# A change to a kernel

A Trainium2 kernel in raw Bass. Each change is traced through the code before it is run; then its result is given, and at the end why.

## The inputs

From the reference program:

~~~python
kernel_name = 'mk_gnn_ffn_d1_gnn_r8_f9ee32'
~~~

The reference program's inputs, by name, type and shape:

~~~text
x: float32 [6250, 256]
src: int32 [200000]
dst: int32 [200000]
edge_type_16: int32 [200000]
L0_gnn_relvectors: float32 [16, 256]
L0_gnn_w_ih: float32 [768, 256]
L0_gnn_w_hh: float32 [768, 256]
L0_gnn_b_ih: float32 [768]
L0_gnn_b_hh: float32 [768]
L0_ffn_Wg: float32 [256, 8]
L0_ffn_bg: float32 [8]
L0_ffn_W1: float32 [8, 256, 512]
L0_ffn_b1: float32 [8, 512]
L0_ffn_W2: float32 [8, 512, 256]
L0_ffn_b2: float32 [8, 256]
~~~

## The kernel

This version passes the check below. Parts that the changes do not touch are left out, as marked.

~~~python
from contextlib import ExitStack
from math import ceil, floor, sqrt
import numpy as np
import concourse.bass as bass
from concourse import mybir
F32 = mybir.dt.float32
BF16 = mybir.dt.bfloat16
F16 = mybir.dt.float16
F32R = mybir.dt.float32r
I32 = mybir.dt.int32
I16 = mybir.dt.int16
U8 = mybir.dt.uint8
# ... lines 13 to 17 left out
N, D, E, R = 6250, 256, 200000, 16
# ... lines 19 to 53 left out
SUB = 125
# ... lines 55 to 57 left out
LN_J = 8
# ... lines 59 to 76 left out
WJOBS = 16
# ... lines 78 to 118 left out
def plan():
# ... lines 120 to 141 left out
    order, begin, h, left = [], [], WJOBS, list(range(TILES))
# ... lines 143 to 184 left out
        before = out[-1][-1] if out else None
# ... lines 186 to 200 left out
def stage_of(h, offset):
    return [i for i in range(TILES) if BEGIN[i] + offset == h]
# ... lines 203 to 244 left out
def gnn_ffn_kernel(nc, x, src, dst, etype, rel, w_ih, w_hh, b_ih, b_hh, Wg, bg, W1, b1, W2, b2,
# ... lines 246 to 250 left out
    with ExitStack() as ctx:
# ... lines 252 to 271 left out
        bias = sb("bias", [128, 44])
        half_rz = sb("half_rz", [128, 4])
        b1c = bias[:, 0:32].rearrange("p (e s) -> p e s", e=NE)
        bihc = bias[:, 32:38]
        bhhc = bias[:, 38:44]
        wmax = sb("wmax", [128, WJOBS])
# ... lines 278 to 299 left out
        mv = sb("mv", [128, 2, LN_J, 2])
        var = sb("var", [128, 2, LN_J])
        std = sb("std", [128, 2, LN_J])
        rstd = sb("rstd", [128, 2, LN_J])
        nmr = sb("nmr", [128, 2, LN_J])
# ... lines 305 to 363 left out
        x1 = sb("x1", [SUB, 2, D])
        xrow = sb("xrow", [SUB, 2, 2, D + 1])
# ... lines 366 to 369 left out
        scores = sb("scores", [SUB, 2, NE])
        top = sb("top", [SUB, 2, 8])
        topi = sb("topi", [SUB, 2, 8], U32)
        topf = sb("topf", [SUB, 2, 8])
        m12 = sb("m12", [SUB, 2, 2, NE])
        mask = sb("mask", [SUB, 2, NE], F16)
        pos = sb("pos", [SUB, 2, NE])
        prod = sb("prod", [SUB, 2, 2, NE])
        slot_f = sb("slot_f", [SUB, 4])
        slots = sb("slots", [SUB, 2, 4], I32)
        with ExitStack() as keys:
            slo_i = keys.enter_context(nc.sbuf_tensor("slo_i", [128, HEAD * GC], I16))
        lone = sb("lone", [128, ROWS_IN, 2 * 2 * 128], F16)
        cone = sb("cone", [128, ROWS_IN, 2 * 2 * IOTA], F16)
        wone = sb("wone", [128, 2, SC, AWX], F16)
        tone = sb("tone", [128, 2, FULL], F16)
        slo = sb("slo", [128, HEAD * GC], F16)
        acc = sb("acc", [128, KT, ACOLS])
        with ExitStack() as early:
            to_slots = early.enter_context(nc.sbuf_tensor("to_slots", [GMAX, len(WIDTHS), 128], F32))
        s_h = sb("s_h", [128, D], F32R)
        s_l = sb("s_l", [128, D], F32R)
        mergem = sb("mergem", [128, MERGE], F32R)
        wih_h = sb("wih_h", [128, KT, 3 * D], F32R)
        wih_l = sb("wih_l", [128, KT, 3 * D], F32R)
        whh_h = sb("whh_h", [128, KT, 3 * D], F32R)
        whh_l = sb("whh_l", [128, KT, 3 * D], F32R)
        pads = c_cols[:, NCOL + NROWC:].rearrange("p (j q) -> p j q", j=2)
        nat_i = nat[:, :, :, :].bitcast(I32)
        comb = src_t[:, 0:HEAD * GC].bitcast(F16)
        rel_raw, rel_rest = cone[0:R, 0, 0:2 * D].bitcast(F32), cone[0:R, 1, 0:2 * D].bitcast(F32)
        P = [ctx.enter_context(nc.psum_tensor(f"P{b}", [128, 512], F32)) for b in range(8)]
        names = """
            s_const s_ones s_pads s_wnat s_weights s_rel s_ln_var s_ln_std s_ln_coef s_ln_h s_part1 s_rest1 s_natf
            s_viol s_violb s_natd s_base s_based s_tr s_dst_out s_tr_out s_flag s_bias s_zero s_small s_init
            s_head
            idx_ready onehots counts_done cts_ready agg_done acc_added
# ... lines 407 to 413 stand in the diff
            tx_done xh_ready xl_ready w1_ready l1_done gelu_done g_high g_low l2_done y_out firsts_ready
            dve_chain late_chain
        """.split()
        (s_const, s_ones, s_pads, s_wnat, s_weights, s_rel, s_ln_var, s_ln_std, s_ln_coef, s_ln_h, s_part1, s_rest1, s_natf,
         s_viol, s_violb, s_natd, s_base, s_based, s_tr, s_dst_out, s_tr_out, s_flag, s_bias, s_zero, s_small, s_init,
         s_head,
         idx_ready, onehots, counts_done, cts_ready, agg_done, acc_added,
# ... lines 421 to 427 stand in the diff
         tx_done, xh_ready, xl_ready, w1_ready, l1_done, gelu_done, g_high, g_low, l2_done, y_out, firsts_ready,
         dve_chain, late_chain) = [sem(n) for n in names]
        s_nat = [sem(f"s_nat{n}") for n in range(3)]
        s_xc = [sem(f"s_xc{c}") for c in range(XB)]
        s_hst = [sem(f"s_hst{c}") for c in range(LN_CH + 1)]
        gathered = [sem(f"gathered{r}") for r in range(RING_G)]
        scattered = [sem(f"scattered{n}") for n in range(2)]
        x_in = [sem(f"x_in{n}") for n in range(XR)]
        y_added = [sem(f"y_added{n}") for n in range(2)]
        def table_whole(eng):
            for c in range(LN_CH + 1):
                eng.wait_ge(s_hst[c], 16)
        def types_of(buf, k):
            return buf[:, k, 0:SC * R].rearrange("p (s r) -> p s r", r=R)
        def types_full(buf, k, j):
            return buf[:, k, j * R:j * R + 128]
        def chunk_pairs(buf, row, size):
            return buf[:, (HEAD - 1 - row) % ROWS_IN, 0:4 * size].rearrange("p (m i t) -> p m i t", m=2, t=2)
        def chunk_rows(c):
            return (128, LN_J) if c < LN_CH else (LN_REST, 1)
        def paths(eng, fast, general):
            eng.wait_ge(s_flag, 1)
            bad = eng.value_load(flag[0:1, 0:1], min_val=0, max_val=4 * RT * GC * 128)
            with eng.If(bad < 1):
                fast()
            with eng.Else():
                general()
            eng.end_ifs()
        def zone_batches():
            at = 0
            for first, end, k, aw, size in ZONES:
                n = (end - first) * GC // (k * size)
                yield first, end, k, aw, size, slice(at, at + n)
                at += n
        def in_tail(t):
            return RING0 + (T * t) % LIVE
        def pass1_at(h):
            return h - 3 if 3 <= h <= WJOBS + 2 else None
        block = ctx.enter_context(nc.Block())
        @block.sync
        def _(sp):
# ... lines 469 to 503 left out
                sp.dma_start(bgb[:, j * NE:(j + 1) * NE], bg.rearrange("(a e) -> a e", a=1).to_broadcast([128, NE])).then_inc(s_weights, 16)
            for to, a in ((tri, c_half[:, 2 * IOTA:2 * IOTA + 256]), (rowc, c_cols[:, NCOL:NCOL + NROWC])):
                sp.dma_start(to[:, :], a).then_inc(s_weights, 16)
            for c in range(LN_CH + 1):
                sp.wait_ge(s_rest1, c + 1)
                if c + XB <= LN_CH:
                    load_chunk(c + XB)
                if c < LN_CH:
                    rows_ = h_dram[c * LN_J * 128:(c + 1) * LN_J * 128, :].rearrange("(j p) q -> p j q", p=128)
                    sp.dma_start(rows_, hs[:, c * LN_J:(c + 1) * LN_J, :]).then_inc(s_hst[c], 16)
                else:
                    sp.dma_start(h_dram[128 * LN_ROWS:N, :], hs[0:LN_REST, HI - 1, :]).then_inc(s_hst[c], 16)
            sp.wait_ge(s_base, 1)
            sp.dma_start(base_dram.rearrange("(r p c) -> p r c", r=RT, p=128), place[:, :, :]).then_inc(s_based, 16)
            sp.wait_ge(s_based, 16)
            for first, end, k, aw, size, c in zone_batches():
                zone = base_dram[GC * first:GC * end].rearrange("(c g k) -> g c k", g=size, k=k)
                sp.dma_start(group_i[0:size, c].unsqueeze(2), zone[:, :, 0:1], allow_slow_non_contiguous=True).then_inc(s_groups, 16)
            tail = base_dram.rearrange("(n k) -> n k", k=GC)[HEAD:GROUPS, 0:1]
            sp.dma_start(base_i[0:1, :], tail.rearrange("n k -> k n"), allow_slow_non_contiguous=True).then_inc(s_groups, 16)
            table_whole(sp)
            sp.dma_start(xs_dram[NE * RS:NE * RS + TB, :].rearrange("(j p) q -> p j q", p=128),
                         pads).then_inc(s_init, 16)
            for e in range(NE):
                sp.dma_start(xs_dram[e * RS:e * RS + TB, :].rearrange("(j p) q -> p j q", p=128), pads).then_inc(s_init, 16)
            def node_rows(t, i):
                return t[T * ORDER[i]:T * ORDER[i] + T, :].rearrange("(j p) d -> p j d", p=SUB)
            def load_raw(job):
                e = job % NE
                if job < NE:
                    sp.dma_start(raw[:, :].rearrange("p (k h) -> p k h", k=KT),
                                 W1[e].rearrange("(k p) h -> p k h", p=128)).then_inc(raw_loaded, 16)
                else:
                    sp.dma_start(raw[:, :].rearrange("p (s d) -> p s d", s=HS),
                                 W2[e].rearrange("(s p) d -> p s d", p=128)).then_inc(raw_loaded, 16)
            sp.dma_start(h_in[:, :, :], node_rows(h_dram, 0)).then_inc(h_loaded, 16)
            sp.dma_start(x1[:, :, :], node_rows(x, 0)).then_inc(x_loaded, 16)
            for job in range(WJOBS):
                if job:
                    sp.wait_ge(w_maxed, job)
                load_raw(job)
            for i in range(TILES):
                if i + 1 < TILES:
                    sp.wait_ge(h_trans, i + 1)
                    sp.dma_start(h_in[:, :, :], node_rows(h_dram, i + 1)).then_inc(h_loaded, 16)
                job = i - 1
                if job == 0:
                    sp.wait_ge(w_maxed, WJOBS)
                    load_raw(0)
                if i == FREE_TILE:
                    sp.wait_ge(head_free, 1)
                    sp.wait_ge(w_stored, 16 * WJOBS)
                    for e in range(NE):
                        sp.dma_start(w_all[:, e, :], w_dram[e]).then_inc(w_loaded, 16)
                sp.wait_ge(x1_ready, i + 1)
                sp.dma_start(node_rows(out, i), x1[:, :, :]).then_inc(x_stored, 16)
                if 0 <= job < WJOBS:
                    sp.wait_ge(w_low, job + 1)
                    half = (job // NE) * 2 * WCH
                    sp.dma_start(w_dram[job % NE][:, half:half + 2 * WCH],
                                 parts[:, :, :].rearrange("p a n -> p (a n)")).then_inc(w_stored, 16)
                    if job + 1 < WJOBS:
                        load_raw(job + 1)
                if i + 1 < TILES:
                    sp.wait_ge(x2n_ready, i + 1)
                    sp.wait_ge(x_stored, 16 * (i + 1))
                    sp.dma_start(x1[:, :, :], node_rows(x, i + 1)).then_inc(x_loaded, 16)
            sp.wait_ge(tab_ready, 1)
            for n in range(2):
                sp.wait_ge(scattered[n], 64 * ((TILES + 1 - n) // 2))
            sp.wait_ge(s_init, 16 * (NE + 1))
            sp.wait_ge(x_stored, 16 * TILES)
            for b in range(BLOCKS):
                if b >= XR:
                    sp.wait_ge(y_added[b % 2], 32 * ((b - XR) // 2 + 1))
                at = sp.value_load(tab[0:1, b:b + 1], min_val=0, max_val=NE * RS)
                sp.dma_start(xrows[:, b % XR, :, :], xs_dram[ds(at, TB), :].rearrange("(j p) q -> p j q", p=128)).then_inc(x_in[b % XR], 16)
                if b == 1:
                    sp.dma_start(b2bc[:, :, :].rearrange("p e d -> p (e d)"),
                                 b2.rearrange("e d -> (e d)").rearrange("(a n) -> a n", a=1).to_broadcast([128, NE * D])).then_inc(late_loaded, 16)
            for n in range(2):
                sp.wait_ge(y_added[n], 32 * ((BLOCKS + 1 - n) // 2))
        @block.gpsimd
        def _(pool):
            nc.gpsimd.memset(acc[:, :, :], 0.0).then_inc(s_zero, 1)
            nc.gpsimd.memset(ones[:, :], 1.0).then_inc(s_ones, 1)
            for c in range(2):
                pool.wait_ge(s_nat[c + 1], 16 * 3)
                nc.gpsimd.tensor_copy(nat[:, c + 1, :, :], nat_i[:, c + 1, :, :]).then_inc(s_natf, 1)
            pool.wait_ge(s_tr, 3 * RT + 6)
# ... lines 594 to 603 left out
            def scatter(i):
                pool.wait_ge(slots_ready, i + 1)
                for c in range(2):
                    for j in range(2):
                        nc.gpsimd.indirect_dma_start(
                            out=xs_dram, out_offset=bass.IndirectOffsetOnAxis(ap=slots[:, i % 2, c * 2 + j:c * 2 + j + 1], axis=0),
                            in_=xrow[:, i % 2, j, :], in_offset=None).then_inc(scattered[i % 2], 16)
# ... lines 611 to 651 left out
        def _(act):
# ... lines 653 to 663 left out
            def roots(c):
                np_, nj = chunk_rows(c)
                act.wait_ge(s_ln_var, c + 1)
                nc.scalar.activation(std[0:np_, c % 2, 0:nj], var[0:np_, c % 2, 0:nj], ACT.Sqrt, scale=DOWN * DOWN).then_inc(s_ln_std, 1)
            roots(0)
            for c in range(LN_CH + 1):
                np_, nj = chunk_rows(c)
                act.wait_ge(s_ln_coef, c + 1)
                for j in range(nj):
                    ins = nc.scalar.activation(xc[0:np_, c % XB, j, :], xc[0:np_, c % XB, j, :], ACT.Identity,
                                               bias=nmr[0:np_, c % 2, j:j + 1], scale=rstd[0:np_, c % 2, j:j + 1])
# ... lines 675 to 702 left out
                                         bank[:, 0:HIS * aw].rearrange("p (h w) -> p h w", w=aw), ACT.Copy).then_inc(a_moved, 1)
                else:
                    nc.scalar.activation(amat[:, b % 2, :, s * aw:(s + n) * aw].rearrange("p h (g w) -> p h g w", w=aw),
                                         bank[:, 0:n * HIS * aw].rearrange("p (g h w) -> p h g w", g=n, w=aw), ACT.Copy).then_inc(a_moved, n)
            def high_sums(b):
                act.wait_ge(a_cons, b + 1)
                if b:
                    act.wait_ge(a_merged, b)
                used = BATCHED[b][1] * BATCHED[b][2]
                nc.scalar.activation(s_h[0:used, :], P[1 + 3 * (b % 2)][0:used, 0:D], ACT.Copy).then_inc(a_high, 1)
            def copy_hT(i):
                act.wait_ge(h_trans, i + 1)
                if i:
                    act.wait_ge(gru_ready, i)
                nc.scalar.activation(h_h[:, :, :].rearrange("p k t -> p (k t)"), P[6][:, 0:KT * T], ACT.Copy, scale=DOWN).then_inc(hT_ready, 1)
            def bias_hn(i):
                act.wait_ge(hn_done, i + 1)
                if i:
                    act.wait_ge(gru_trans, i)
                for m in range(KT):
                    ins = nc.scalar.activation(oT[:, m, :], P[7][:, m * T:(m + 1) * T], ACT.Identity, bias=bhhc[:, 4 + m:5 + m])
                ins.then_inc(hn_ready, 1)
            def gate_r(i):
                act.wait_ge(r_done, i + 1)
                for m in range(KT):
                    ins = nc.scalar.activation(rT[:, m, :], P[6][:, m * T:(m + 1) * T], ACT.Tanh, bias=half_rz[:, m:m + 1], scale=0.5)
                ins.then_inc(r_ready, 1)
            def gate_z(i):
                act.wait_ge(z_done, i + 1)
                for m in range(KT):
                    ins = nc.scalar.activation(zT[:, m, :], P[6][:, m * T:(m + 1) * T], ACT.Tanh, bias=half_rz[:, 2 + m:3 + m], scale=0.5)
                ins.then_inc(z_ready, 1)
            def gate_n(i):
                act.wait_ge(pre_n, i + 1)
                for m in range(KT):
                    ins = nc.scalar.activation(rT[:, m, :], oT[:, m, :], ACT.Tanh, bias=bihc[:, 4 + m:5 + m])
                ins.then_inc(n_ready, 1)
# ... lines 740 to 745 stand in the diff
            def high_weights(job):
                if job == 0:
                    act.wait_ge(w_scales, 1)
                act.wait_ge(raw_loaded, 16 * (WJOBS + job + 1))
                if job:
                    act.wait_ge(w_stored, 16 * job)
                nc.scalar.activation(parts[:, 0, :], raw[:, :], ACT.Copy, scale=(s1_up, s2_up)[job // NE]).then_inc(w_high, 1)
            def fast():
                act.wait_ge(s_small, 1)
                move_counts(0)
                for h in range(ENDS):
# ... lines 757 to 763 stand in the diff
                    bursts = bursts_of(h)
                    for g in bursts[0] if bursts else []:
                        move_group(g)
                    for i in stage_of(h, 0):
                        copy_hT(i)
                    for i in stage_of(h, 2):
                        gate_r(i)
                        if 1 <= i <= WJOBS:
                            high_weights(i - 1)
                    for i in stage_of(h, 4):
                        gate_z(i)
                        gate_n(i)
# ... lines 776 to 781 stand in the diff
            def general():
                act.wait_ge(s_small, 1)
                for b in range(BANDS):
                    with act.Fori(0, STEPS * BW) as v:
                        act.wait_ge(g_counts, v + (b * (STEPS * BW) + 1))
                        nc.scalar.activation(cts[:, :], P[0][:, 256:256 + STEP_G * WIN], ACT.Copy).then_inc(g_cts, 1)
                    for i in range(b * BT, b * BT + BT):
                        copy_hT(i)
                        bias_hn(i)
                        gate_r(i)
                        if 1 <= i <= WJOBS:
                            high_weights(i - 1)
# ... lines 794 to 799 stand in the diff
                act.wait_ge(tx_done, b + 1)
                if b >= 2:
                    act.wait_ge(l1_done, 2 * (b - 1))
                nc.scalar.activation(xh[:, b % 2, :, :].rearrange("p k t -> p (k t)"), P[5][:, :], ACT.Copy).then_inc(xh_ready, 1)
            def gelu(b):
                if b >= 2:
                    act.wait_ge(l2_done, b - 1)
                for q in range(2):
                    p = 2 * b + q
                    act.wait_ge(l1_done, p + 1)
                    for s in (2 * q, 2 * q + 1):
                        ins = nc.scalar.activation(gT[:, b % 2, s, :], P[2 + p % 3][:, (s % 2) * TB:(s % 2 + 1) * TB], ACT.Gelu,
                                                   bias=b1cur[:, b % 2, s:s + 1], scale=z_down)
                    ins.then_inc(gelu_done, 1)
                    act.wait_ge(gelu_done, p + 1)
                    nc.scalar.activation(gh[:, b % 2, 2 * q:2 * q + 2, :], gT[:, b % 2, 2 * q:2 * q + 2, :], ACT.Copy,
                                         scale=g_up).then_inc(g_high, 1)
            high_rows(0)
            high_rows(1)
            gelu(0)
            for b in range(BLOCKS):
                if b + 2 < BLOCKS:
                    high_rows(b + 2)
                if b + 1 < BLOCKS:
                    gelu(b + 1)
        @block.vector
        def _(dve):
            count = [0]
            def link(ins):
                count[0] += 1
                ins.then_inc(dve_chain, 1)
                dve.wait_ge(dve_chain, count[0])
            nc.vector.memset(zero[:, :], 0.0)
            nc.vector.memset(tone[:, :, SC * R:FULL], 0.0)
            nc.vector.memset(onetype[:, :, SC * R:FULL], 0.0)
            link(nc.vector.memset(rels[:, :, :], 0.0))
            nc.vector.memset(nat[:, 1:3, RT - 1, :], 0.0)
            nc.vector.memset(nat_i[:, 0, RT - 1, :], -1).then_inc(s_pads, 1)
            nc.vector.memset(hs[96:128, HI - 1, :], 0.0).then_inc(s_head, 1)
            def statistics(c):
# ... lines 840 to 845 left out
                for j in range(nj):
                    ins = nc.vector.bn_aggr(mv[0:np_, b, j, :], st[0:np_, j, :])
                link(ins)
                nc.vector.tensor_scalar_add(var[0:np_, b, 0:nj], mv[0:np_, b, 0:nj, 1], EPS).then_inc(s_ln_var, 1)
            def coefficients(c):
# ... lines 851 to 855 left out
                link(nc.vector.reciprocal(rstd[0:np_, b, 0:nj], std[0:np_, b, 0:nj]))
                nc.vector.scalar_tensor_tensor(nmr[0:np_, b, 0:nj], mv[0:np_, b, 0:nj, 0], -1.0, rstd[0:np_, b, 0:nj],
                                               ALU.mult, ALU.mult).then_inc(s_ln_coef, 1)
                dve.wait_ge(s_ln_coef, c + 1)
            def rest(c):
# ... lines 861 to 863 left out
                nc.vector.tensor_tensor(at[:, :, D:PD], xc[0:np_, c % XB, 0:nj, :], at[:, :, 0:D], ALU.subtract).then_inc(s_rest1, 1)
# ... lines 865 to 873 left out
            def first_targets():
                link(nc.vector.tensor_scalar(tmin[:, :], nat[:, 0, RT - 1, :], 0.0, BIG, ALU.is_lt, ALU.mult))
# ... lines 876 to 878 left out
            def bases():
# ... lines 880 to 883 left out
                link(nc.vector.tensor_tensor(max2[:, :, :], max2[:, :, :], is_two.unsqueeze(2).to_broadcast([128, RT, 2]), ALU.mult))
                link(nc.vector.tensor_tensor(max4[:, :], max4[:, :], is_four, ALU.mult))
# ... lines 886 to 888 left out
                link(nc.vector.tensor_tensor(base4[:, :, :], base4[:, :, :], each(w_less), ALU.subtract))
# ... lines 890 to 898 left out
                link(nc.vector.tensor_tensor(lap[:, :, :], lap[:, :, :], each(lap_row), ALU.mult))
                link(nc.vector.tensor_tensor(lap[:, :, :], base4[:, :, :], lap[:, :, :], ALU.subtract))
# ... lines 901 to 905 left out
                link(nc.vector.tensor_scalar(base_, base_, ok[:, 0:1], None, ALU.mult))
                nc.vector.tensor_tensor(chunks, chunks, base_.unsqueeze(2).to_broadcast([128, RT * GC, CH]), ALU.subtract).then_inc(s_natd, 1)
# ... lines 908 to 913 left out
            def small_weights():
                dve.wait_ge(s_rel, 16)
                link(nc.vector.tensor_scalar(rel_rest, rel_raw, UP, None, ALU.mult))
                for part in range(PARTS):
                    link(nc.vector.tensor_copy(rels[0:R, part, :], rel_rest))
                    if part + 1 < PARTS:
                        link(nc.vector.tensor_tensor(rel_rest, rel_rest, rels[0:R, part, :], ALU.subtract))
                dve.wait_ge(s_weights, 16 * 5)
                link(nc.vector.tensor_copy(wg3[:, :, 0, :], wg[:, :, :]))
                link(nc.vector.tensor_tensor(wg_rest[:, :, :], wg[:, :, :], wg3[:, :, 0, :], ALU.subtract))
                link(nc.vector.tensor_copy(wg3[:, :, 1, :], wg_rest[:, :, :]))
                link(nc.vector.tensor_tensor(wg3[:, :, 2, :], wg_rest[:, :, :], wg3[:, :, 1, :], ALU.subtract))
                nc.vector.tensor_scalar(bgb[:, :], bgb[:, :], UP, None, ALU.mult)
# ... lines 927 to 929 left out
                for q in range(6):
                    (low_w, high_w), m = ((wih_l, wih_h), (whh_l, whh_h))[q // 3], q % 3
                    nc.vector.tensor_tensor(low_w[:, :, m * 256:(m + 1) * 256],
                                            P[(6, 7, 2, 3, 4, 5)[q]][:, :].rearrange("p (k m) -> p k m", k=KT),
                                            high_w[:, :, m * 256:(m + 1) * 256], ALU.subtract)
                dve.wait_ge(s_bias, 1)
                link(nc.vector.tensor_copy(bias[:, :], P[1][:, 0:44]))
                link(nc.vector.tensor_tensor(half_rz[:, :], bihc[:, 0:4], bhhc[:, 0:4], ALU.add))
                nc.vector.tensor_scalar(half_rz[:, :], half_rz[:, :], 0.5, None, ALU.mult).then_inc(s_small, 1)
# ... lines 939 to 992 left out
            def head_keys():
# ... lines 994 to 996 left out
                link(nc.vector.tensor_tensor(comb[:, :], src_t[:, 0:n], slo_i[:, :], ALU.subtract))
# ... lines 998 to 1000 left out
                for first, end, k, aw, size, c in zone_batches():
                    r = slice(GC * first, GC * end)
                    ins = nc.vector.scalar_tensor_tensor(comb[:, r], comb[:, r], aw / 128.0, dst_t[:, r], ALU.mult, ALU.add)
# ... lines 1004 to 1035 left out
            def low_sums(b):
# ... lines 1037 to 1041 left out
                link(nc.vector.tensor_tensor(s_l[0:used, :], P[1 + 3 * (b % 2)][0:used, 0:D], s_h[0:used, :], ALU.subtract))
# ... lines 1043 to 1053 left out
            def take_sums(i, at, clear):
                if i:
                    dve.wait_ge(z_done, i)
                    dve.wait_ge(in_done, i)
                sums = acc[:, :, at:at + T]
                link(nc.vector.tensor_scalar(red_h[:, :, :], sums, DOWN, None, ALU.mult))
                nc.vector.scalar_tensor_tensor(red_l[:, :, :], sums, DOWN, red_h[:, :, :], ALU.mult, ALU.subtract).then_inc(red_ready, 1)
# ... lines 1061 to 1077 left out
                    link(nc.vector.tensor_tensor(here, acc[:, :, ring_at:ring_at + T], here, ALU.add))
                take_sums(i, T * t if t <= BOUNDARY else ring_at, ring_at if t >= BOUNDARY else None)
            def low_h(i):
                dve.wait_ge(hT_ready, i + 1)
                nc.vector.scalar_tensor_tensor(h_l[:, :, :].rearrange("p k t -> p (k t)"), P[6][:, 0:KT * T], DOWN,
                                               h_h[:, :, :].rearrange("p k t -> p (k t)"), ALU.mult, ALU.subtract).then_inc(h_l_ready, 1)
            def add_rhn(i):
                dve.wait_ge(r_ready, i + 1)
                dve.wait_ge(hn_ready, i + 1)
                nc.vector.scalar_tensor_tensor(oT[:, :, :], rT[:, :, :], 1.0, oT[:, :, :], ALU.add, ALU.mult).then_inc(rhn_ready, 1)
            def add_in(i):
                dve.wait_ge(rhn_ready, i + 1)
                dve.wait_ge(in_done, i + 1)
                flat_o = oT[:, :, :].rearrange("p m t -> p (m t)")
                nc.vector.scalar_tensor_tensor(flat_o, flat_o, 0.5, P[7][:, 0:KT * T], ALU.mult, ALU.add).then_inc(pre_n, 1)
            def blend(i):
                dve.wait_ge(n_ready, i + 1)
                link(nc.vector.tensor_tensor(oT[:, :, :], h_h[:, :, :], rT[:, :, :], ALU.subtract))
                link(nc.vector.tensor_tensor(oT[:, :, :], oT[:, :, :], h_l[:, :, :], ALU.add))
                dve.wait_ge(z_ready, i + 1)
                link(nc.vector.scalar_tensor_tensor(oT[:, :, :], zT[:, :, :], 1.0, oT[:, :, :], ALU.add, ALU.mult))
                nc.vector.scalar_tensor_tensor(oT[:, :, :], oT[:, :, :], 0.5, rT[:, :, :], ALU.mult, ALU.add).then_inc(gru_ready, 1)
            def residual(i):
                dve.wait_ge(gru_trans, i + 1)
                dve.wait_ge(x_loaded, 16 * (i + 1))
                x1f = x1[:, :, :].rearrange("p j d -> p (j d)")
                nc.vector.tensor_tensor(x1f, P[5][0:SUB, :], x1f, ALU.add).then_inc(x1_ready, 1)
                dve.wait_ge(x1_ready, i + 1)
                for j in range(2):
                    ins = nc.vector.bn_stats(st[0:SUB, j, :], x1[:, j, :])
                link(ins)
                for j in range(2):
                    ins = nc.vector.bn_aggr(mv[0:SUB, 0, j, :], st[0:SUB, j, :])
                link(ins)
                nc.vector.tensor_scalar_add(var[0:SUB, 0, 0:2], mv[0:SUB, 0, 0:2, 1], EPS).then_inc(var_ready, 1)
            def second_norm(i, t):
                dve.wait_ge(std_ready, i + 1)
                if i >= 2:
# ... lines 1116 to 1125 stand in the diff
                                        x2h[:, :, :].rearrange("p k t -> p (k t)"), ALU.subtract).then_inc(x2l_ready, 1)
            def choose(i):
                dve.wait_ge(scores_done, i + 1)
                by = P[5][0:SUB, 0:2 * PARTS * NE].rearrange("p (j a e) -> p j a e", j=2, a=PARTS)
                link(nc.vector.tensor_tensor(scores[:, :, :], by[:, :, 2, :], bgb[0:SUB, :].rearrange("p (j e) -> p j e", j=2), ALU.add))
                link(nc.vector.tensor_tensor(scores[:, :, :], by[:, :, 1, :], scores[:, :, :], ALU.add))
                link(nc.vector.tensor_tensor(scores[:, :, :], by[:, :, 0, :], scores[:, :, :], ALU.add))
                for j in range(2):
                    ins = nc.vector.max(top[:, j, :], scores[:, j, :])
                link(ins)
                for j in range(2):
                    ins = nc.vector.max_index(topi[:, j, :], top[:, j, :], scores[:, j, :])
                link(ins)
                link(nc.vector.tensor_copy(topf[:, :, :], topi[:, :, :]))
                for c in range(2):
                    ins = nc.vector.tensor_tensor(m12[:, c, :, :], ramp[0:SUB, 0:NE].unsqueeze(1).to_broadcast([SUB, 2, NE]),
                                                  topf[:, :, c:c + 1].to_broadcast([SUB, 2, NE]), ALU.is_equal)
                link(ins)
                nc.vector.tensor_tensor(mask[:, :, :], m12[:, 0, :, :], m12[:, 1, :, :], ALU.add).then_inc(mask_ready, 1)
            def number(i):
                dve.wait_ge(ranks_done, i + 1)
                got = P[5][0:SUB, 64:64 + 3 * NE].rearrange("p (j e) -> p j e", j=3)
                link(nc.vector.tensor_tensor(pos[:, :, :], got[:, 0:2, :], carry[0:SUB, :].unsqueeze(1).to_broadcast([SUB, 2, NE]), ALU.add))
                nc.vector.tensor_tensor(carry[0:SUB, :], got[:, 2, :], carry[0:SUB, :], ALU.add)
                link(nc.vector.tensor_tensor(prod[:, :, :, :], m12[:, :, :, :], pos[:, :, :].unsqueeze(1).to_broadcast([SUB, 2, 2, NE]), ALU.mult))
                link(nc.vector.tensor_reduce(slot_f[:, :], prod[:, :, :, :].rearrange("p c j e -> p (c j) e"), AX, ALU.add))
                nc.vector.tensor_copy(slots[:, i % 2, :], slot_f[:, :]).then_inc(slots_ready, 1)
            def weight_max(job):
                dve.wait_ge(raw_loaded, 16 * (job + 1))
                nc.vector.tensor_reduce(wmax[:, job:job + 1], raw[:, :], AX, ALU.max, apply_absolute_value=True).then_inc(w_maxed, 1)
            def weight_tops():
                dve.wait_ge(w_maxed, WJOBS)
                nc.vector.tensor_reduce(wtops[:, 0:1], wmax[:, 0:NE], AX, ALU.max)
                nc.vector.tensor_reduce(wtops[:, 1:2], wmax[:, NE:WJOBS], AX, ALU.max)
                nc.vector.tensor_reduce(wtops[:, 2:3], bias[:, 0:32], AX, ALU.max, apply_absolute_value=True).then_inc(w_tops, 1)
            def weight_diag():
                dve.wait_ge(w_trans, 1)
# ... lines 1163 to 1165 left out
                nc.vector.tensor_scalar(wdiag[:, :], ident[0:3, 0:3], wtop[:, 0:1], None, ALU.mult).then_inc(w_diag, 1)
            def weight_scales():
                dve.wait_ge(w_spread, 1)
                link(nc.vector.tensor_copy(wpow[:, :], P[5][:, 0:3]))
                nc.vector.tensor_scalar(gbound[:, 0:1], wpow[:, 0:1], 1024.0, None, ALU.mult)
                link(nc.vector.tensor_scalar(gbound[:, 1:2], wpow[:, 2:3], 4.0, None, ALU.mult))
# ... lines 1172 to 1174 left out
                nc.vector.tensor_scalar(s1_up, gbound[:, 0:1], 2.0 ** 14, None, ALU.mult)
                nc.vector.tensor_scalar(s2_up, gbound[:, 1:2], 2.0 ** 14, None, ALU.mult)
                nc.vector.tensor_scalar(z_down, wpow[:, 0:1], DOWN * 2.0 ** -14, None, ALU.mult)
                nc.vector.tensor_scalar(g_up, gbound[:, 3:4], 2.0 ** 15, None, ALU.mult)
                link(nc.vector.tensor_tensor(y_down, wpow[:, 1:2], gbound[:, 2:3], ALU.mult))
                nc.vector.tensor_scalar(y_down, y_down, 2.0 ** -29, None, ALU.mult).then_inc(w_scales, 1)
                dve.wait_ge(w_scales, 1)
            def low_weights(job):
                dve.wait_ge(w_high, job + 1)
                nc.vector.scalar_tensor_tensor(parts[:, 1, :], raw[:, :], (s1_up, s2_up)[job // NE], parts[:, 0, :],
                                               ALU.mult, ALU.subtract).then_inc(w_low, 1)
            before_paths = count[0]
            def fast():
# ... lines 1188 to 1192 left out
                for h in range(ENDS):
# ... lines 1194 to 1202 left out
                    for i in stage_of(h, 2):
                        low_h(i)
                    for i in stage_of(h, 4):
                        add_rhn(i)
                    for i in stage_of(h, 5):
                        add_in(i)
                        if 1 <= i <= WJOBS:
                            low_weights(i - 1)
                    for i in stage_of(h, 12):
# ... lines 1212 to 1214 left out
                    for i in stage_of(h, 2):
                        fast_sums(i)
                    for i in stage_of(h, 6):
                        blend(i)
                    for i in stage_of(h, 10):
                        low_x2(i)
                    for i in stage_of(h, 12):
# ... lines 1222 to 1230 left out
                    for i in stage_of(h, 7):
                        residual(i)
                    for i in stage_of(h, 8):
# ... lines 1234 to 1238 left out
                    if h == WJOBS + 3:
                        weight_tops()
                    if h == WJOBS + 4:
                        weight_diag()
                    if h == WJOBS + 5:
                        weight_scales()
            def general():
                count[0] = before_paths
                small_weights()
                for job in range(WJOBS):
                    weight_max(job)
# ... lines 1250 to 1269 left out
                for b in range(BANDS):
# ... lines 1271 to 1297 left out
                    for i in range(b * BT, b * BT + BT):
# ... lines 1299 to 1304 left out
                        if 1 <= i <= WJOBS:
# ... lines 1306 to 1323 left out
            def tables():
# ... lines 1325 to 1329 left out
                after(nc.vector.tensor_tensor(n_e, carry[0:1, :], first, ALU.subtract))
# ... lines 1331 to 1333 left out
                after(nc.vector.tensor_tensor(wide, lower, n_b.unsqueeze(1).to_broadcast([1, NE, NE]), ALU.mult))
# ... lines 1335 to 1341 left out
                after(nc.vector.tensor_scalar(which, blocks, -float(TB), None, ALU.mult))
                after(nc.vector.tensor_tensor(step[:, 0:NE - 1], carry[0:1, 1:NE], carry[0:1, 0:NE - 1], ALU.subtract))
                after(nc.vector.scalar_tensor_tensor(step, n_b, float(TB), step, ALU.mult, ALU.add))
                after(nc.vector.tensor_tensor(len_[:, :, :], le[:, :, :], step.unsqueeze(1).to_broadcast(shape), ALU.mult))
                after(nc.vector.tensor_scalar(row, which, carry[0:1, 0:1], float(-TB), ALU.add, ALU.add))
                nc.vector.tensor_scalar(past, of, float(NE) - 0.5, float(NE * RS), ALU.is_ge, ALU.mult)
# ... lines 1348 to 1352 left out
            def first_blocks():
# ... lines 1354 to 1357 left out
                after(nc.vector.tensor_tensor(len_[:, :, :], le[:, :, :], n_b.unsqueeze(1).to_broadcast(shape), ALU.mult))
                nc.vector.tensor_scalar(dead, of, float(NE) - 0.5, None, ALU.is_ge)
                after(nc.vector.tensor_reduce(earlier, len_[:, :, :], AX, ALU.add))
                after(nc.vector.tensor_tensor(dead, dead, blocks, ALU.mult))
# ... lines 1362 to 1372 left out
            def low_rows(b):
                dve.wait_ge(xh_ready, b + 1)
                nc.vector.tensor_tensor(xl[:, b % 2, :, :].rearrange("p k t -> p (k t)"), P[5][:, :],
                                        xh[:, b % 2, :, :].rearrange("p k t -> p (k t)"), ALU.subtract).then_inc(xl_ready, 1)
            def low_g(b):
                for q in range(2):
                    dve.wait_ge(g_high, 2 * b + q + 1)
                    nc.vector.scalar_tensor_tensor(gl[:, b % 2, 2 * q:2 * q + 2, :], gT[:, b % 2, 2 * q:2 * q + 2, :], g_up,
                                                   gh[:, b % 2, 2 * q:2 * q + 2, :], ALU.mult, ALU.subtract).then_inc(g_low, 1)
            def give(b):
# ... lines 1383 to 1387 left out
                nc.vector.scalar_tensor_tensor(yo[:, b % 2, :, :], P[6 + b % 2][:, :].rearrange("p (j d) -> p j d", j=2), y_down,
                                               b2bc[:, ds(which[b], 1), :].to_broadcast([128, 2, D]), ALU.mult, ALU.add).then_inc(y_out, 1)
# ... lines 1390 to 1404 left out
        def _(pe):
# ... lines 1406 to 1524 left out
            def transpose_h(i):
                pe.wait_ge(h_loaded, 16 * (i + 1))
                if i:
                    pe.wait_ge(z_ready, i)
# ... lines 1529 to 1545 left out
            def gate_hn(i):
                pe.wait_ge(h_l_ready, i + 1)
                if i:
                    pe.wait_ge(pre_n, i)
# ... lines 1550 to 1553 left out
            def gate_in(i):
                pe.wait_ge(hn_ready, i + 1)
                gate(P[7], 2 * D, "x").then_inc(in_done, 1)
            def gate_z(i):
                pe.wait_ge(r_ready, i + 1)
                gate(P[6], D, "hx").then_inc(z_done, 1)
            def transpose_gru(i):
                pe.wait_ge(gru_ready, i + 1)
# ... lines 1562 to 1567 left out
                ins.then_inc(gru_trans, 1)
            def transpose_x2(i):
                pe.wait_ge(x2n_ready, i + 1)
                for k in range(KT):
                    for j in range(2):
                        at = k * T + j * SUB
                        ins = nc.tensor.transpose(P[5][:, at:at + SUB], xrow[:, i % 2, j, k * 128:(k + 1) * 128], ident[0:SUB, 0:SUB])
                ins.then_inc(x2_trans, 1)
# ... lines 1576 to 1591 left out
            def weight_transpose():
                pe.wait_ge(w_tops, 1)
                nc.tensor.transpose(P[5][0:3, 0:128], wtops[:, :], ident[:, :]).then_inc(w_trans, 1)
            def weight_spread():
                pe.wait_ge(w_diag, 1)
                nc.tensor.matmul(P[5][:, 0:3], ones3[:, :], wdiag[:, :], start=True, stop=True).then_inc(w_spread, 1)
            def fast():
                pe.wait_ge(s_small, 1)
                pe.wait_ge(s_groups, 16 * (len(ZONES) + 1) + 1)
                for first, end, k, aw, size, c in zone_batches():
                    ins = nc.tensor.matmul(P[4][:, c], to_slots[0:size, WIDTHS.index(aw), :], group_f[0:size, c], start=True, stop=True)
                ins.then_inc(s_slots, 1)
                next_counts(0)
                for h in range(ENDS):
                    n, s = divmod(h, 2)
                    bursts = bursts_of(h)
                    for i in stage_of(h, 0):
                        transpose_h(i)
                    for i in stage_of(h, 6):
                        transpose_gru(i)
                    if bursts:
                        head_burst(bursts[0])
                    if s == 0 and n < NS:
                        sums(n)
                    for i in stage_of(h, 2):
                        gate_r(i)
                    for i in stage_of(h, 3):
                        gate_in(i)
                    for i in stage_of(h, 3):
                        gate_z(i)
                    for i in stage_of(h, 10):
                        score(i)
                    of = max(len(bursts), 1)
                    for m in range(of):
                        if h in PIECE_AT:
                            head_piece(*PIECE_AT[h], m, of)
                        if m + 1 < len(bursts):
# ... lines 1629 to 1635 stand in the diff
                    if s == 1 and n + 1 < NS:
                        next_counts(n + 1)
                    if h + 2 in ADDED_AT:
                        merge(ADDED_AT.index(h + 2))
                    if h == WJOBS + 3:
                        weight_transpose()
                    if h == WJOBS + 4:
                        weight_spread()
                    if h == max(PIECE_AT):
                        pe.wait_ge(a_cons, BATCHES)
                        pe.nop(nofuse=True).then_inc(head_free, 1)
            def general():
                pe.wait_ge(s_small, 1)
                pe.nop(nofuse=True).then_inc(head_free, 1)
                weight_transpose()
                weight_spread()
                for b in range(BANDS):
                    with pe.Fori(0, STEPS // RING_S) as q:
                        n = b * (STEPS // RING_S) + q
                        for r in range(RING_S):
                            for g in range(STEP_G):
                                pe.wait_ge(gathered[r * STEP_G + g], n * (16 * GC) + 16 * GC)
                            s = n * RING_S + r
                            pe.wait_ge(g_type, s + 1)
                            pe.nop(nofuse=True)
                            with pe.Fori(0, BW) as w:
                                v = s * BW + w
                                pe.wait_ge(g_onehot, v + 1)
                                relation_counts(0).then_inc(g_counts, 1)
                                pe.wait_ge(g_cts, v + 1)
                                relations()
                                products(r, 0, 0)
                                products(r, 0, 1).then_inc(g_agg, 1)
                    for i in range(b * BT, b * BT + BT):
                        transpose_h(i)
                        gate_hn(i)
                        gate_r(i)
# ... lines 1673 to 1749 left out
~~~

## The check

Each version is built for the chip and then run in the instruction-level simulator with its race detector on. The run must end, and the outputs must be finite and agree with the reference within bounds. A version can fail by a data race, a semaphore race, a deadlock, NaN or inf, wrong values, a read of memory that it has not written, or a refusal by the build. The simulator fills memory that was never written with NaN and refuses most reads of bytes that still belong to an earlier tile.

## Change 1, to the kernel above

~~~diff
--- before.py
+++ after.py
@@ -407,7 +407,7 @@
             a_ready a_used a_windows a_group a_moved a_cons a_high a_low a_merged a_added s_groups s_slots
             g_idx g_type g_onehot g_counts g_cts g_agg g_half g_added g_ramp
             h_loaded x_loaded x_stored h_trans hT_ready h_l_ready red_ready hn_done hn_ready r_done r_ready rhn_ready
-            z_done z_ready in_done pre_n n_ready gru_ready gru_trans x1_ready var_ready std_ready x2n_ready x2_trans
+            z_done z_ready in_done pre_n n_ready gru_ready gru_trans x1_ready var_ready std_ready coef_ready x2n_ready x2_trans
             x2h_ready x2l_ready scores_done mask_ready ranks_done slots_ready
             raw_loaded w_maxed w_tops w_trans w_diag w_spread w_scales w_high w_low w_stored w_loaded
             head_free tab_ready late_loaded
@@ -421,7 +421,7 @@
          a_ready, a_used, a_windows, a_group, a_moved, a_cons, a_high, a_low, a_merged, a_added, s_groups, s_slots,
          g_idx, g_type, g_onehot, g_counts, g_cts, g_agg, g_half, g_added, g_ramp,
          h_loaded, x_loaded, x_stored, h_trans, hT_ready, h_l_ready, red_ready, hn_done, hn_ready, r_done, r_ready, rhn_ready,
-         z_done, z_ready, in_done, pre_n, n_ready, gru_ready, gru_trans, x1_ready, var_ready, std_ready, x2n_ready, x2_trans,
+         z_done, z_ready, in_done, pre_n, n_ready, gru_ready, gru_trans, x1_ready, var_ready, std_ready, coef_ready, x2n_ready, x2_trans,
          x2h_ready, x2l_ready, scores_done, mask_ready, ranks_done, slots_ready,
          raw_loaded, w_maxed, w_tops, w_trans, w_diag, w_spread, w_scales, w_high, w_low, w_stored, w_loaded,
          head_free, tab_ready, late_loaded,
@@ -740,6 +740,12 @@
             def root(i):
                 act.wait_ge(var_ready, i + 1)
                 nc.scalar.activation(std[0:SUB, 0, 0:2], var[0:SUB, 0, 0:2], ACT.Sqrt, scale=DOWN * DOWN).then_inc(std_ready, 1)
+            def norm_rows(i):
+                act.wait_ge(coef_ready, i + 1)
+                for j in range(2):
+                    ins = nc.scalar.activation(xrow[:, i % 2, j, 0:D], x1[:, j, :], ACT.Identity,
+                                               bias=nmr[0:SUB, 0, j:j + 1], scale=rstd[0:SUB, 0, j:j + 1])
+                ins.then_inc(x2n_ready, 1)
             def high_x2(i):
                 act.wait_ge(x2_trans, i + 1)
                 nc.scalar.activation(x2h[:, :, :].rearrange("p k t -> p (k t)"), P[5][:, 0:KT * T], ACT.Copy).then_inc(x2h_ready, 1)
@@ -757,7 +763,7 @@
                     n, s = divmod(h, 2)
                     for i in stage_of(h, 2):
                         bias_hn(i)
-                    for i in stage_of(h, 7):
+                    for i in stage_of(h, 8):
                         root(i)
                     if h + 4 in ADDED_AT:
                         high_sums(ADDED_AT.index(h + 4))
@@ -776,6 +782,8 @@
                     for g in groups_of(h)[len(bursts[0]):] if bursts else []:
                         move_group(g)
                     for i in stage_of(h, 8):
+                        norm_rows(i)
+                    for i in stage_of(h, 9):
                         high_x2(i)
                     if s == 1 and n + 1 < NS:
                         move_counts(n + 1)
@@ -794,6 +802,7 @@
                         gate_n(i)
                         gate_z(i)
                         root(i)
+                        norm_rows(i)
                         high_x2(i)
             paths(act, fast, general)
             def high_rows(b):
@@ -1116,10 +1125,8 @@
                     dve.wait_ge(scattered[i % 2], 64 * (i // 2))
                 link(nc.vector.reciprocal(rstd[0:SUB, 0, 0:2], std[0:SUB, 0, 0:2]))
                 nc.vector.tensor_scalar(xrow[:, i % 2, :, D:D + 1].bitcast(I32), tok[0:SUB, :].unsqueeze(2), float(T * t), None, ALU.add)
-                for j in range(2):
-                    ins = nc.vector.tensor_scalar(xrow[:, i % 2, j, 0:D], x1[:, j, :], mv[0:SUB, 0, j, 0:1], rstd[0:SUB, 0, j:j + 1],
-                                                  ALU.subtract, ALU.mult)
-                ins.then_inc(x2n_ready, 1)
+                nc.vector.scalar_tensor_tensor(nmr[0:SUB, 0, 0:2], mv[0:SUB, 0, 0:2, 0], -1.0, rstd[0:SUB, 0, 0:2],
+                                               ALU.mult, ALU.mult).then_inc(coef_ready, 1)
             def low_x2(i):
                 dve.wait_ge(x2h_ready, i + 1)
                 nc.vector.tensor_tensor(x2l[:, :, :].rearrange("p k t -> p (k t)"), P[5][:, 0:KT * T],
@@ -1629,7 +1636,7 @@
                             head_burst(bursts[m + 1])
                     for i in stage_of(h, 1):
                         gate_hn(i)
-                    for i in stage_of(h, 8):
+                    for i in stage_of(h, 9):
                         transpose_x2(i)
                     for i in stage_of(h, 11):
                         rank(i)
~~~

### Trace

1. The diff, hunk by hunk.
- Names and unpacking: `coef_ready` is inserted between `std_ready` and `x2n_ready` in both lists.
- ACT definitions: `norm_rows(i)` reads `x1`, `nmr[0:SUB, 0, j]` and `rstd[0:SUB, 0, j]`, writes `xrow[:, i % 2, j, 0:D]` and increments `x2n_ready`.
- ACT `fast`: `root` moves from stage 7 to 8, `norm_rows` is at stage 8 late in the body, and `high_x2` moves from 8 to 9.
- ACT `general`: `norm_rows(i)` sits between `root(i)` and `high_x2(i)`.
- DVE `second_norm`: two `tensor_scalar` writes of `xrow` are replaced by one write of `nmr[0:SUB, 0, 0:2]` with `coef_ready`.
- PE `fast`: `transpose_x2` moves from stage 8 to 9 (writes P[5]).

2. Do names and handles still pair? Both lists read `... std_ready coef_ready x2n_ready x2_trans`, so `zip` order is kept. One semaphore is added; the Trainium skill's overview gives 256 per core. About 115 named ones are visible, plus arrays, of which `RING_G` is left out, so the exact total cannot be formed.

3. Operand legality. `nmr` is `[128, 2, LN_J]` with LN_J = 8; `nmr[0:SUB, 0, 0:2]` is [125, 2], like `mv[0:SUB, 0, 0:2, 0]` and `rstd[0:SUB, 0, 0:2]`. All are F32 in SBUF starting at partition 0. On ACT, bias and scale are [125, 1] per-partition operands, which the ScalarE page allows ("immediates or `[128,1]` per-partition pointer operands"). Input [125, 256] matches output `xrow[..., 0:D]`, D = 256. No space grows.

4. Values. Old: (x - mean) * rstd. New: rstd * x + nmr with nmr = mean * -1.0 * rstd. Both equal the same thing. `std` is taken with `scale=DOWN * DOWN`, so `rstd` carries the inverse factor, and `nmr` inherits it, once. Could rounding matter? The difference is an fp32 rounding in the bias; ACT applies scale and bias as one fused multiply-add. Only a near-exact tie between expert scores could flip. That stays a small residual risk.

5. Inside `second_norm`: the reciprocal is in `link(...)`, which waits `dve_chain`, so `nmr` reads a finished `rstd`. `mv` was finished by `link(ins)` in `residual`. The token column write sits between them unlinked, into `xrow[..., D:D+1]`, disjoint from 0:D. ACT sees `coef_ready` only after the `nmr` write completes, and `rstd` was already waited for.

6. Does ACT write `xrow[:, i % 2]` while scatter i-2 reads it? DVE executes `dve.wait_ge(scattered[i % 2], 64 * (i // 2))` before the increment of `coef_ready`. For i = 2 it waits 64 on slot 0, i.e. the four scatters of tile 0. ACT waits `coef_ready >= 3`, so the order carries over. PE's read of tile 0's rows finished before `scores_done`, which DVE waited for in `choose(0)` on the way to `slots_ready` and that scatter.

7. Does scatter i read finished rows? Pool waits `slots_ready`; that follows `ranks_done`, `mask_ready`, `scores_done`, which needs the transposes, and those wait `x2n_ready, i + 1`, now incremented by ACT's second row write. ACT is strict FIFO, so j = 0 finishes before it. The token column is an older DVE instruction, several linked ones before `slots_ready`. Ordered.

8. Is `x1` reloaded under ACT? SP waits `x2n_ready, i + 1` and `x_stored, 16 * (i + 1)` before loading tile i+1. `x2n_ready` now means ACT's reads are done, and DVE's `bn_stats` reads precede `coef_ready`. `norm_rows(i)` reads what `residual(i)` wrote, with `x1_ready` waited on DVE before `coef_ready`. Closed by these two waits.

9. Can DVE overwrite `rstd` or `nmr` for tile i+1 while `norm_rows(i)` reads them? `second_norm(i+1)` waits `std_ready, i + 2`, incremented by `root(i+1)`. Is `root(i+1)` behind `norm_rows(i)` on ACT? That needs BEGIN[i+1] > BEGIN[i]; `plan` is left out. But `copy_hT(i+1)` waits `h_trans`, PE's `transpose_h(i+1)` waits `z_ready, i+1`, and ACT issues `gate_z(i)` at BEGIN[i]+4 behind stage-0 work of that h. So the passing kernel must have a spacing of at least 5, and `norm_rows(i)` at B+8 precedes `root(i+1)` at B+13 or later. In `general` the order is per tile. Also, the first layer norm's ACT reads of `nmr[.., 0, ..]` precede every `root` on the same queue.

10. `var` and `std` with the later root: `residual(i+1)` rewrites `var` only after `second_norm(i)` has waited `std_ready, i + 1`, in DVE order. `std` for i+1 is written by ACT after waiting `var_ready, i + 2`, which follows DVE's reciprocal of i. Closed.

11. Deadlock with the new stages, B = BEGIN[i]. Root at B+8 waits `residual(i)` at DVE B+7; before, ACT at the start of B+7 waited for DVE's stage-7 work of the same h, so this is looser. DVE's `second_norm` at stage 8 waits that root, before which ACT has `bias_hn` of another tile only; its inputs are `low_h` (DVE stage 2, in an earlier part of the h) and PE `gate_hn`, one h earlier.

12. `norm_rows(i)` late in B+8 waits `second_norm(i)`. Formerly `high_x2(i)` stood there and waited PE `transpose_x2`, which itself waited the same `second_norm`. The new chain is a prefix of the old one. Ahead of it, with a spacing of 6, `gate_r(i+1)` needs `red_ready` from `fast_sums`, in DVE's part before stage 7. `high_weights(i)` there needs `load_raw(i)`, which SP issues before its `x2n_ready` wait of tile i. No cycle.

13. B+9: PE `transpose_x2(i)` waits ACT at B+8, then `high_x2(i)` at ACT B+9 waits PE. With a spacing of 8, `gate_hn(i+1)` stands before `transpose_x2(i)` on PE at B+9 and waits `low_h(i+1)` at DVE B+10. DVE reaches it before `low_x2(i)` in that body, and `copy_hT(i+1)` was at ACT B+8, before `norm_rows(i)`. What follows `high_x2` on ACT is `move_counts(n+1)`, fed by `next_counts`, which already stood behind `gate_hn` on PE. So the held part gains no new dependence. DVE lines 1194 to 1202 are left out and are not judged.

14. B+10: PE `score(i)` needs `low_x2(i)` at DVE B+10, which needs `high_x2(i)` at ACT B+9; PE has already issued B+9 fully. It closes. SP at `FREE_TILE` waits `head_free`, before the `x1` store; moving `transpose_x2` later cannot make PE wait sooner.

15. P[5] reuse. `transpose_x2(i)` follows `x2n_ready`, hence `coef_ready`, hence DVE's read of P[5] in `residual(i)`. The next writer is `score(i)` at B+10, whose place is unchanged and which needs `low_x2`. `transpose_gru(i+1)` is at B'+6; a spacing of 5 would put it at B+11, ahead of `rank(i)`, and the waits of lines 1562 to 1567 are left out, but that relation is untouched. The weight uses of P[5] at h = 19 and 20 precede stage 6 of tile 0, which starts at `h = WJOBS` = 16 or later, giving 22.

16. General path: ACT runs `root`, `norm_rows`, `high_x2`; DVE's lines 1299 to 1304 are left out, but `second_norm` needs `std_ready`, already signalled by `root`, and then feeds `coef_ready`. PE and SP wait `x2n_ready` as before.

17. Weighing: no fault was met. The riskiest new access is ACT's read of `rstd`/`nmr` against DVE's rewrite for the next tile, closed by `dve.wait_ge(std_ready, i + 1)` together with ACT's FIFO order. The remaining doubts are the hidden stage schedule and a near-tie in the routing. The forecast is a pass.

Verdict before the run: it passes the check (chance of passing: 87 in 100).

### Result

The version deadlocked.

~~~text
DeadlockException: Deadlock detected!
simulate(): machine quiescent with 13 timeline(s) still parked — deadlock:
  Core 0: ACT waits for SP, SP waits for ACT.
  The program has branches, so an instruction said to be still to come may never run.
  Core 0: ACT is stuck at I-6927 (Activation, kernel.py:758): raw_loaded (Sem185) is 256 and must be >= 272. SP I-172 (DMACopy, kernel.py:534) would add 16, but comes 3 instructions after I-167, where SP is stuck; 15 more instructions would add to it.
  Core 0: SP is stuck at I-167 (EventSemaphore, just before kernel.py:570): x2n_ready (Sem177) is 0 and must be >= 1. ACT I-6935 (Activation, kernel.py:746) would add 1, but comes 5 instructions after I-6927, where AC
~~~

## Trying a fix

ACT stands in `high_weights(0)`: 16 * (WJOBS + 0 + 1) = 272 on `raw_loaded`, which is 256 after the sixteen maximum loads. The missing 16 come from `load_raw(0)`, which SP issues at i = 1, after its wait `x2n_ready >= 1` at the end of i = 0. The change made `norm_rows(0)` the only source of that count and put it behind stage 2 on ACT. `high_weights(0)` belongs to tile 1, likely six steps after tile 0, so both meet at one h and the cycle closes; the message is cut at ACT's position. Step 12's rule, load before the `x2n_ready` wait, holds for later jobs but not for job 0. The repair must issue that load before the wait. Doing it on SP leaves all ACT stages alone, unlike moving `norm_rows`.

~~~diff
--- before.py
+++ after.py
@@ -548,7 +548,4 @@
                     sp.dma_start(h_in[:, :, :], node_rows(h_dram, i + 1)).then_inc(h_loaded, 16)
                 job = i - 1
-                if job == 0:
-                    sp.wait_ge(w_maxed, WJOBS)
-                    load_raw(0)
                 if i == FREE_TILE:
                     sp.wait_ge(head_free, 1)
@@ -558,4 +555,7 @@
                 sp.wait_ge(x1_ready, i + 1)
                 sp.dma_start(node_rows(out, i), x1[:, :, :]).then_inc(x_stored, 16)
+                if i == 0:
+                    sp.wait_ge(w_maxed, WJOBS)
+                    load_raw(0)
                 if 0 <= job < WJOBS:
                     sp.wait_ge(w_low, job + 1)
~~~

SP now issues `load_raw(0)` after `x1_ready >= 1` and before it waits for `x2n_ready`, so ACT can pass `high_weights(0)` and reach `norm_rows(0)`. The wait on `w_maxed` still guards the last read of `raw`, and the order of counts on `raw_loaded` is unchanged. Later jobs already load before that wait. The remaining risk is a left-out user of `raw` or a stage dependence that this deadlock hid; neither looks likely. Chance of passing: 85 in 100.

The patched version passed the check.

The run confirms the cause and the placement in the fast path; the patched version was not run on a chip. The patch cures the fault: `load_raw(0)` no longer stands behind `x2n_ready`, while its own wait on `w_maxed` stays. All of the change remains. SP now issues this load before tile 1's `x1` load instead of after it. "Likely six steps after tile 0" was a guess at the left-out `plan`; that `norm_rows(0)` comes behind `high_weights(0)` on ACT is given by the message, which puts it 5 instructions later. "The repair must issue that load before the wait" was too strong: placing `norm_rows(0)` ahead of `high_weights(0)` on ACT would break this cycle too, but that was not run.

## Why change 1 failed

The rule comes from the code: each queue stays at an unmet wait, and each increment is behind the other. Before the change DVE incremented `x2n_ready` after `std_ready`, and `root(0)` stood ahead of `high_weights(0)` on ACT, so SP was freed without ACT passing that line. The Trainium skill's hang page names unsatisfiable semaphore waits as a cause of hangs, so a chip taking this path would hang too (not run).

The trace in hindsight. Step 12 went wrong in its sentence on `load_raw(i)`. It holds for i >= 1, where trip i issues `load_raw(job + 1)`, which is `load_raw(i)`, before that trip's wait on `x2n_ready`. The first trip was assumed to follow the general formula, although its load comes from the branch `if job == 0:`. Writing out SP's trips 0 and 1 beside `if 1 <= i <= WJOBS:` and `high_weights(i - 1)` would have shown it.

Calling the new chain "a prefix of the old one" also misled. It covered ACT's own wait but not SP, whose release had moved from DVE to a late place on ACT. Step 8 checked `x2n_ready` only for the safety of `x1`, and step 16's "PE and SP wait `x2n_ready` as before" has the same gap, though this cycle does not arise in the general path, since `norm_rows(0)` precedes tile 1. "No cycle" at the end of step 12 is false as well, and "No fault was met" in step 17 falls with it.

To carry over. When a change moves a semaphore's increment to another engine, list what every waiter issues behind that wait, and check whether the new engine needs any of it, directly or through another engine, before reaching the increment. Do this for the first trip separately where a prologue branch such as `if job == 0:` breaks the steady pattern.
